# A change to a kernel

A Trainium2 kernel in Tile. Each change is traced through the code before it is run; then its result is given, and at the end why.

## The inputs

From the reference program:

~~~python
kernel_name = 'mk_xattn_seq_d2_seqx_r4_93c8c7'
~~~

The reference program's inputs, by name, type and shape:

~~~text
x: float32 [4, 512, 320]
ctx_768: float32 [4, 1601, 192]
L0_xattn_n1_g: float32 [320]
L0_xattn_n1_b: float32 [320]
L0_xattn_q1: float32 [320, 320]
L0_xattn_k1: float32 [320, 320]
L0_xattn_v1: float32 [320, 320]
L0_xattn_o1_w: float32 [320, 320]
L0_xattn_o1_b: float32 [320]
L0_xattn_n2_g: float32 [320]
L0_xattn_n2_b: float32 [320]
L0_xattn_q2: float32 [320, 320]
L0_xattn_k2: float32 [192, 320]
L0_xattn_v2: float32 [192, 320]
L0_xattn_o2_w: float32 [320, 320]
L0_xattn_o2_b: float32 [320]
L0_xattn_n3_g: float32 [320]
L0_xattn_n3_b: float32 [320]
L0_xattn_ff_w1: float32 [320, 2560]
L0_xattn_ff_b1: float32 [2560]
L0_xattn_ff_w2: float32 [1280, 320]
L0_xattn_ff_b2: float32 [320]
L1_xattn_n1_g: float32 [320]
L1_xattn_n1_b: float32 [320]
L1_xattn_q1: float32 [320, 320]
L1_xattn_k1: float32 [320, 320]
L1_xattn_v1: float32 [320, 320]
L1_xattn_o1_w: float32 [320, 320]
L1_xattn_o1_b: float32 [320]
L1_xattn_n2_g: float32 [320]
L1_xattn_n2_b: float32 [320]
L1_xattn_q2: float32 [320, 320]
L1_xattn_k2: float32 [192, 320]
L1_xattn_v2: float32 [192, 320]
L1_xattn_o2_w: float32 [320, 320]
L1_xattn_o2_b: float32 [320]
L1_xattn_n3_g: float32 [320]
L1_xattn_n3_b: float32 [320]
L1_xattn_ff_w1: float32 [320, 2560]
L1_xattn_ff_b1: float32 [2560]
L1_xattn_ff_w2: float32 [1280, 320]
L1_xattn_ff_b2: float32 [320]
~~~

## The kernel

This version passes the check below. Parts that the changes do not touch are left out, as marked.

~~~python
from collections import deque
from contextlib import ExitStack
import concourse.bass as bass
import concourse.tile as tile
from concourse import mybir
from concourse.masks import make_identity
from concourse._compat import with_exitstack
F32 = mybir.dt.float32
F32R = mybir.dt.float32r
I32 = mybir.dt.int32
AF = mybir.ActivationFunctionType
ALU = mybir.AluOpType
AX = mybir.AxisListType
PSUM = bass.MemoryType.PSUM
B, N, D = 4, 512, 320
S2, CTX = 1601, 192
H, DH = 20, 16
FF = 4 * D
L = 2
EPS = 1e-5
P = 128
NQ = N // P
G, HG = 5, 4
GD = HG * DH
SLOT = 32
GT = GD // SLOT
VW = DH + 1
NC2 = (S2 + P - 1) // P
DK = [(0, 0, 112), (1, 112, 112), (2, 224, 96)]
CK = [(0, 0, 96), (1, 96, 96)]
KB = CTX // 32
QT = (NC2 - 1) * 32
TAIL = S2 - 4 * QT
PIECE = (QT + 32) // 4
NHC = FF // P
AHEAD = 8
PARTS = [(0, 2 * HG), (2 * HG, H)]
FK = [(0, 0, P), (1, P, P)]
REST = D - 2 * P
NAMES = (
# ... lines 41 to 43 left out
    def __init__(self):
        self.at = {"PE": 0.0, "ACT": 0.0, "DVE": 0.0}
        self.free = [i * 1e-6 for i in range(8)]
        self.ready = [0.0] * 8
        self.bank_of = {}
        self.tiles = {}
        self.mode = None
        self.opens = {}
    def first(self):
        i = min(range(8), key=lambda i: self.free[i])
        assert self.free[i] < 1e8, self.bank_of
        return i
    def give(self, i, t):
        self.bank_of = {n: k for n, k in self.bank_of.items() if k != i}
        self.bank_of[t.tensor.name] = i
        self.opens[i] = self.free[i]
        self.free[i] = 1e9
    def unread(self, t):
        b = self.bank_of[t.tensor.name]
        self.free[b] = self.ready[b]
# ... lines 64 to 98 left out
def slices(n, k):
    out, at = [], 0
    for i in range(k):
        w = n // k + (i < n % k)
        out.append((at, w))
        at += w
    return out
@with_exitstack
def kernel_body(ctx: ExitStack, tc: tile.TileContext, x, context, ws, out):
    nc = tc.nc
    dma = nc.sync.dma_start
    const = ctx.enter_context(tc.tile_pool(name="const", bufs=1))
    wpool = ctx.enter_context(tc.tile_pool(name="weights", bufs=1))
    one = ctx.enter_context(tc.tile_pool(name="one", bufs=1))
    two = ctx.enter_context(tc.tile_pool(name="two", bufs=2))
    three = ctx.enter_context(tc.tile_pool(name="three", bufs=3))
    dram = ctx.enter_context(tc.tile_pool(name="dram", bufs=1, space=bass.MemoryType.DRAM))
    ps = ctx.enter_context(tc.tile_pool(name="ps", bufs=1, space=PSUM))
    pace_of = Pace()
    see = pace_of.see
    def bank(name, shape=(P, 512)):
        i = pace_of.first()
        t = ps.tile(list(shape), F32, tag=f"bank{i}", name=name)
        pace_of.give(i, t)
        return t
    ctx.enter_context(tc.manual_schedule())
    ident = const.tile([P, P], F32, name="ident")
    make_identity(nc, ident)
    mvs = [const.tile([P, 6, 2], F32, name=f"mv{i}") for i in range(2)]
    for mv in mvs:
        nc.gpsimd.memset(mv[:, NQ:], 1.0)
    columns_of = const.tile([P, NC2 * H * VW + SLOT - VW], F32, name="vals")
    nc.gpsimd.memset(columns_of, 1.0)
    vals = columns_of[:, : NC2 * H * VW].rearrange("p (c h w) -> p c h w", h=H, w=VW)
    nmax = [const.tile([P, (HG + 1) * NQ], F32, name=f"nmax{i}") for i in range(2)]
    for nm in nmax:
        nc.gpsimd.memset(nm[:, HG * NQ :], 0.0)
    kbuf = [const.tile([P, 4 * QT + P], F32, name=f"kT{i}") for i in range(4)]
    qbuf = [const.tile([P, 2, 2, N // 2], F32, name=f"q{i}") for i in range(5)]
    mrows = [const.tile([P, N], F32, name=f"m{i}") for i in range(2)]
    for m in mrows:
        nc.gpsimd.memset(m, 0.0)
    units_of = const.tile([P, P], F32, name="units")
# ... lines 142 to 145 left out
    xrows = [const.tile([P, NQ * D + W3 - D], F32, name=f"x{b}") for b in range(B)]
# ... lines 147 to 150 left out
    def load_x(b):
        src = x[b].rearrange("(c p) d -> p c d", p=P)
        def part(t):
            dma(out=xs[b][:, t], in_=src[:, t])
            loaded[b] = clock["round"] if t == NQ - 1 else 1 << 30
        return [lambda t=t: part(t) for t in range(NQ)]
    wself = wpool.tile([P, 9 * D], F32, name="wself")
    wq1, wk1, wv1 = (wself[:, i * 3 * D : (i + 1) * 3 * D].rearrange("p (k d) -> p k d", d=D) for i in range(3))
    wo = wpool.tile([P, 3, D], F32, name="wo")
    w1 = wpool.tile([P, 2, 2 * FF], F32, name="w1")
# ... lines 161 to 165 left out
    w1r = wpool.tile([P, FF], F32, name="w1r")
    w2 = wpool.tile([P, NHC, D], F32, name="w2")
# ... lines 168 to 175 left out
    own = const.tile([P, 7, N], F32, name="pr")
# ... lines 177 to 182 left out
    def place():
        these = places[at_place["kind"]]
        at_place["i"] = (at_place["i"] + 1) % len(these)
        return these[at_place["i"]]
    b1 = wpool.tile([P, 2 * NHC], F32, name="b1")
    brow = [wpool.tile([P, D], F32, name=f"brow{i}") for i in range(2)]
    lng = [wpool.tile([P, 3], F32, name=f"lng{i}") for i in range(3)]
    lnb = [wpool.tile([P, 3], F32, name=f"lnb{i}") for i in range(3)]
    loads = deque()
    def now(fs):
        for f in fs:
            f()
    def load_rows(t, w, chunks):
        return [lambda k=k, at=at, n=n: dma(out=t[:n, k, :], in_=w[at : at + n, :]) for k, at, n in chunks]
    def load_columns(t, v, chunks):
        with nc.allow_non_contiguous_dma(reason="a vector's elements go to partitions"):
            for k, at, n in chunks:
                dma(out=t[:n, k : k + 1], in_=v[at : at + n].rearrange("(p o) -> p o", o=1))
    def load_row(t, v):
        dma(out=t, in_=v.rearrange("(o d) -> o d", o=1).to_broadcast([P, D]))
    def load_bias(l, i):
        if i > 2:
            l, i = l + 1, i - 3
        if l < L:
            load_row(brow[(3 * l + i) % 2], ws[l][("o1_b", "o2_b", "ff_b2")[i]])
    def load_norm(l, i):
        for t, v in ((lng[i], ws[l][f"n{i + 1}_g"]), (lnb[i], ws[l][f"n{i + 1}_b"])):
            load_columns(t, v, FK if i == 2 else DK)
            if i == 2:
                for half in range(2):
                    load_columns(t[half * REST :], v, [(2, 2 * P, REST)])
    def load_self(l):
        return [lambda: load_norm(l, 0)] + [
            f for t, n in ((wq1, "q1"), (wk1, "k1"), (wv1, "v1")) for f in load_rows(t, ws[l][n], DK)
        ]
    def load_out(l, name):
        return load_rows(wo, ws[l][name], DK)
    def load_cross(l):
        def quarter(t, n, i):
            dma(out=t[i * 32 : (i + 1) * 32], in_=ws[l][n].rearrange("(k p) d -> p k d", p=32))
        return (
            [lambda: load_norm(l, 1)]
            + load_rows(wq2, ws[l]["q2"], DK)
            + load_rows(wv2, ws[l]["v2"], CK)
            + [lambda t=t, n=n, i=i: quarter(t, n, i) for t, n in ((wk_q, "k2"), (wv_q, "v2")) for i in range(4)]
        )
    def load_ff(l):
        def small():
            load_norm(l, 2)
            with nc.allow_non_contiguous_dma(reason="a vector's elements go to partitions"):
                dma(out=b1, in_=ws[l]["ff_b1"].rearrange("(c p) -> p c", p=P))
        return [small]
    def load_first(l):
        def last_rows(half):
            dma(
                out=w1r[half * REST : (half + 1) * REST, :],
                in_=ws[l]["ff_w1"][2 * P :, half * FF : (half + 1) * FF],
            )
# ... lines 241 to 251 left out
    class Unit:
        def __init__(self, l, kind, b, g):
            self.l, self.kind, self.b, self.g = l, kind, b, g
            self.cross = kind == "cross"
            self.nkeys = S2 if self.cross else N
            self.nch = (self.nkeys + P - 1) // P
            self.cols = [c * P for c in range(self.nch)]
            if self.cross:
                self.cols = [c % 4 * QT + c // 4 * P for c in range(self.nch - 1)] + [4 * QT]
            self.keyed = False
            self.slots = []
# ... lines 263 to 266 left out
            self.valued = 0
            self.steps = 2 * self.nch if kind != "ff" else 2 * NHC + NQ
            self.before = self.other = None
            self.early = False
            self.own = {}
            self.pairs = self.hT = self.q = self.kvT = None
    units = []
    for l in range(L):
# ... lines 275 to 286 left out
    for i, u in enumerate(attn):
        u.n = i
        u.before = attn[i - 1] if i else None
        u.m = (i % (2 * B * G)) % (B * G)
        u.early = u.cross and u.m == 0
        if u.cross:
            u.kT, u.k0 = kbuf[(1, 2, 0, 3)[u.m % 4]], 0
            u.other = attn[i - (6 if u.m == 1 else 3 if u.m == 2 else 4)] if u.m else None
        else:
            part = u.m % 4 if u.m < B * G - 1 else 0
            u.kT, u.k0 = (kbuf[0], part * N) if part < 3 else (kbuf[2], 0)
            u.other = attn[i - 3] if u.m == B * G - 1 else attn[i - 4] if u.m > 3 or u.m == 3 and u.l else None
        u.qbuf = qbuf[4 if u.early else i % 4]
        u.mrow = mrows[i % 2]
    chains = {n: deque() for n in ("divide", "over", "project", "slots", "norm", "context", "early", "proj", "values")}
    clock = {"round": 0, "credit": 0.0, "lights": 0, "slots": 0, "tiles": None}
    ALIKE = ("project", "early", "proj", "values")
    LIGHT = 0.01
    stage = [0] * B
    start = {"on": True}
    def step_bank(shape, name):
        return bank(name, shape)
    def warm(n):
        ps = step_bank([P, 512], "wps")
        for _ in range(n):
            see(nc.tensor.matmul(ps[:, : 4 * P], lhsT=ident, rhs=fill, start=True, stop=True))
        pace_of.unread(ps)
    def yes():
        return True
    def add(chain, cost, f, due, ready=yes, soon=yes):
        chains[chain].append((cost if isinstance(cost, tuple) else (cost,), due, ready, soon, f))
    def late_by(n):
        if clock["tiles"] is None or sum(chains[n][0][0]) < 0.1:
            return 0
        return 0 if (n in ALIKE) == clock["tiles"] else 3
    def pick():
        heads = [
            (q[0][1] + late_by(n), n)
            for n, q in chains.items()
            if q and q[0][2]() and q[0][3]() and (q[0][0][0] != LIGHT or clock["lights"])
        ]
        return min(heads)[1] if heads else None
    def run(chain):
        costs, _, ready, _, f = chains[chain].popleft()
        assert ready(), chain
        f()
        clock["credit"] -= sum(costs)
    def pace():
        todo = []
        for q in chains.values():
            due = 1 << 30
            for costs, d, *_ in reversed(q):
                due = min(due, d)
                todo.append((due, sum(costs)))
        most = total = 0.0
        for due, cost in sorted(todo):
            total += cost
            most = max(most, total / max(1, due - clock["round"]))
        return most
    def next_cost():
        name = pick()
        return None if name is None else sum(chains[name][0][0])
    def tick():
        clock["round"] += 1
        clock["credit"] = max(-2.0, min(4.0, clock["credit"] + pace()))
    def steps(beside, lights=1):
        tick()
        clock["lights"], clock["slots"] = lights, 4
        clock["tiles"] = True if beside is None else None
        done = 0
        while True:
            name = pick()
            if name is None:
                break
            cost = sum(chains[name][0][0])
            if cost >= 0.1:
                share = (2.2, 1.1) if beside else (9.0, 9.0) if beside is False else (0.5, 0.75, 1.5)
                least = cost * share[done] if done < len(share) else 3.0
                if clock["credit"] < (3.0 if beside is False else least):
                    break
                done += 1
                if clock["tiles"] is not None:
                    clock["tiles"] = name in ALIKE
            run(name)
            if cost == LIGHT:
                clock["lights"] -= 1
            clock["slots"] -= name == "slots"
        clock["tiles"] = None
    def until(test, name):
        while not test():
            assert chains[name], name
            run(name)
    def guess_root(var):
        a, h, y = (two.tile([P, 3, 3], F32, tag=f"root{i}", name=f"root{i}")[:, :, :2] for i in range(3))
        z = two.tile([P, 6], F32, tag="root3", name="root3").rearrange("p (a b) -> p a b", b=2)
        see(nc.vector.tensor_scalar(a, var, EPS, None, ALU.add))
        see(nc.vector.tensor_scalar(
            z.bitcast(I32), a.bitcast(I32), 1, None, ALU.logical_shift_right
        ))
        see(nc.vector.tensor_scalar(y.bitcast(I32), z.bitcast(I32), -1, 0x5F3759DF, ALU.mult, ALU.add))
        eng = nc.vector if start["on"] else nc.gpsimd
        eng.tensor_scalar(h, a, -0.5, None, ALU.mult)
        return h, y, z
    def better_root(h, y, z):
        eng = nc.vector if start["on"] else nc.gpsimd
        eng.tensor_tensor(z, y, y, ALU.mult)
        eng.tensor_tensor(z, z, h, ALU.mult)
        if start["on"]:
            eng.scalar_tensor_tensor(y, z, 1.5, y, ALU.add, ALU.mult)
            return
        eng.tensor_scalar(z, z, 1.5, None, ALU.add)
        eng.tensor_tensor(y, y, z, ALU.mult)
    hn_used = []
    readers = []
    def may_overwrite():
        return len(readers) < 2 or readers[-2]()
    def add_norm(l, b, i, put, done, due):
        xb = xs[b]
        s = {}
        def stats(t):
            if t == 0:
                hn_used.append(b)
                mvs.reverse()
                s["mv"] = mvs[0]
            st = three.tile([P, 6], F32, tag="st6", name="st6")
            see(nc.vector.bn_stats(st, xb[:, t, :]))
            see(nc.vector.bn_aggr(s["mv"][:, t, :], st))
        def root(step):
            if step == 0:
                s["root"] = guess_root(s["mv"][:, :, 1])
                s["rstd"] = [s["root"][1][:, t // 2, t % 2 : t % 2 + 1] for t in range(NQ)]
            for _ in range(step + 1):
                better_root(*s["root"])
            s["round"] = clock["round"]
        def normalise(t):
            if t == 0:
                s["hn"] = one.tile([P, NQ, D + REST], F32, tag="hn", name="hn")
# ... lines 424 to 438 left out
        def turn(k, at, n):
            if k == 0:
                s["hT"] = two.tile([P, 3, N], F32, tag="hT", name="hT")
# ... lines 442 to 483 left out
    CGRP = [(c0, min(2, NC2 - c0)) for c0 in range(0, NC2, 2)]
# ... lines 485 to 499 left out
    saved = [dram.tile([P, KB, QT + 32], F32, name=f"ctxT{b}") for b in range(B)]
    saved_tail = [dram.tile([CK[0][2], 2, TAIL], F32, name=f"tail{b}") for b in range(B)]
    outs_of = [dram.tile([G, P, N], F32, name=f"outs{b}") for b in range(B)]
    one_over = [dram.tile([H, N], F32, name=f"over{b}") for b in range(B)]
    def add_context(l, b, put, due, free):
        s = {}
        def tiles():
            s["cT"] = one.tile([P, KB, QT + 32], F32, tag="ctxT", name="ctxT")
            s["tail"] = one.tile([CK[0][2], 2, TAIL], F32, tag="tail", name="tail")
        def later(n):
            return lambda: clock["round"] >= s["round"] + n
        def load(k):
            if k == 0:
                tiles()
                dma(out=s["tail"], in_=saved_tail[b])
            dma(out=s["cT"][:, k : k + 2, :], in_=saved[b][:, k : k + 2, :])
            s["round"] = clock["round"]
        def save(k):
            dma(out=saved[b][:, k, :], in_=s["cT"][:, k, :])
            s["round"] = clock["round"]
# ... lines 520 to 524 left out
        def turn(i):
            if i == 0:
                tiles()
            c0, n = CGRP[i]
            t, _ = ctx_in.pop((b, i))
            for c in range(n):
                at = (c0 + c) * 32
                see(nc.vector.transpose(s["cT"][:, :, at : at + 32], t[:, c, :]))
            if i + 2 < len(CGRP):
                load_context(b, i + 2)
            if i + 1 == len(CGRP):
                s["last"] = t
        def tail():
            ps = step_bank([P, 2, P], "cps")
            for k, at, w in CK:
                see(nc.tensor.transpose(ps[:w, k, :TAIL], s["last"][:TAIL, 0, at : at + w], ident[:TAIL, :TAIL]))
            w = CK[0][2]
            see(nc.scalar.copy(s["tail"], ps[:w, :, :TAIL]))
            s["round"] = clock["round"]
            put(s)
        for i in range(len(CGRP)):
            add(
                "context", LIGHT, lambda i=i: turn(i), due - 2 * (len(CGRP) - i), free if i == 0 else yes,
                lambda i=i: clock["round"] >= ctx_in[b, i][1] + 4,
            )
# ... lines 550 to 553 left out
    def lead(u):
        if u.i == 0:
            return 0
        return units[u.i - (AHEAD - 1 if u.early else 2 if u.m == 0 else 1)].start
    def tiles_of(n):
        return [(f, min(SLOT, n - f)) for f in range(0, n, SLOT)]
    held = {"open": 0}
    def split(x, high):
        eng = nc.vector if start["on"] else nc.gpsimd
        eng.tensor_scalar(high.bitcast(F32R), x, 1.0, None, ALU.mult)
        eng.tensor_tensor(x, x, high, ALU.subtract)
    def rows_of(t, s):
        return t.rearrange("(r s) n -> s r n", s=2)[s]
# ... lines 567 to 569 left out
    def room(kind):
        n = asked[kind] - 2
        return n < 0 or len(sent[kind]) > n and clock["round"] >= sent[kind][n] + 3
    def empty(kind, left):
        while len(groups[kind]) > left:
            g = groups[kind].popleft()
            while g:
                g.popleft()()
    def stages(kind="stage"):
        empty(kind, 1)
        asked[kind] += 1
        if kind == "kstage":
            kstage.reverse()
            return kstage[0]
        if start["on"]:
            t = mine[6 - asked[kind]].rearrange("p (e n) -> p e n", e=2)
        else:
            t = two.tile([P, 2, N // 2], F32, tag="stage", name="stage")
        return [t[:, e] for e in range(2)] + [t]
    def slots_soon(us, fs, name, kind="stage"):
        fs = list(fs)
        done = fs.pop()
        def last():
            done()
            sent[kind].append(clock["round"])
            for u in us:
                setattr(u, name, -9 if start["on"] else clock["round"])
        group = deque(fs + [last])
        groups[kind].append(group)
        for u in us:
# ... lines 600 to 604 left out
    def ready_at(r):
        return lambda: clock["slots"] > 0 and clock["round"] >= r
    def add_proj(u):
        wq, wk = wq2 if u.cross else wq1, wk1
        chain = "early" if u.early else "proj"
        due = lead(u) - (6 if u.cross else 10)
        keys_due, apart = (
            (units[u.i - 4].start, 8) if u.early else (lead(u) - 5, 3) if u.m == 1 else (due - 10, 4)
        ) if u.cross else (due, 0)
        tiles = [
# ... lines 615 to 623 left out
        if u.g == 0:
            last = units[u.before.i - u.before.g] if u.before else None
            def free():
                return last is None or last.made["kv" if last.cross else "k"] == G and last.vmade[1] == last.nch
            if u.cross and not u.early:
                add_context(u.l, u.b, lambda s: u.own.update(kv=s["cT"], tail=s["tail"]), keys_due - 3 * apart - 2, free)
            def hold_context():
                until(lambda: "kv" in u.own, "context")
                u.kvT = u.own["kv"]
            def hold():
                until(lambda: "h" in u.own, "norm")
                u.hT = u.own["h"]
                if not u.cross:
                    u.kvT = u.own["h"]
# ... lines 638 to 664 left out
            def move(i):
                queue = (nc.sync, nc.scalar)[i] if start["on"] else nc.sync
                rows = both[i * GD : (i + 1) * GD].rearrange("r e (o n) -> r o (e n)", o=1)
                queue.dma_start(
                    out=u.qbuf[:, i].rearrange("p e n -> p (e n)"),
                    in_=rows.to_broadcast([GD, 2, N]),
                )
# ... lines 672 to 689 left out
            def move(i):
                queue = (nc.sync, nc.scalar)[i] if start["on"] else nc.sync
                queue.dma_start(
                    out=u.kT[:, u.k0 + i * w : u.k0 + (i + 1) * w],
                    in_=both[i * GD : (i + 1) * GD],
                )
# ... lines 696 to 705 left out
        def keys_of_context(i):
# ... lines 707 to 724 left out
            def move(v, at, where, tail):
                part = both[where : where + GD]
                if tail:
                    to = v.kT[:, 4 * QT :].rearrange("p (a w) -> p a w", a=4)
                    dma(out=to, in_=part[:, :, :, QT - at :])
                    return
                full = v.kT[:, : 4 * QT].rearrange("p (a w) -> p a w", a=4)
                w = min(PIECE, QT - at)
                dma(out=full[:, :, at : at + w], in_=part[:, :, :, :w])
# ... lines 734 to 736 left out
            ]
            last = i + 1 == len(pieces)
            if last:
                fs.append(lambda: first.made.update(kv=first.made["kv"] + len(mates)))
                for v in mates:
                    v.keyed = True
            slots_soon(mates, fs, "kwhen" if last else "kpart", "kstage")
        def unread():
            return u.n < 4 or u.early or attn[u.n - 4].scored == attn[u.n - 4].nch
        def free():
            return all(v.other is None or v.other.scored == v.other.nch for v in mates or [u])
        def add_queries():
            if u.g == 0 and u.cross:
                add(chain, 0.0, hold, due - 4, yes, lambda: "h" in u.own)
            for part in range(parts):
                add(chain, (0.05 + 0.427 / parts,) * 3, lambda part=part: queries(part), units[u.i - 4].start if u.early else due - 2, unread)
        if not u.cross:
            if u.i:
# ... lines 755 to 758 left out
        else:
            for i in range(len(pieces) if mates else 0):
                after = (3 - i) * apart if len(pieces) == 4 else (1 - i) * 2 * apart
                add(chain, 1.1, lambda i=i: keys_of_context(i), keys_due - after, free, lambda: room("kstage"))
            add_queries()
    def add_values(u):
        tail_k = CK if u.cross else DK
        wv = wv2 if u.cross else wv1
        def values(i, c):
            h0, h1 = PARTS[i]
            w = (h1 - h0) * DH
            ps = step_bank([P, 512], "vps")
            r = TAIL if u.cross else P
            source = u.own["tail"] if u.cross else u.kvT
            at = 0 if u.cross else c * P
            for k, _, n in tail_k:
                for f, m in tiles_of(r):
                    see(nc.tensor.matmul(
                        ps[f : f + m, :w],
                        lhsT=source[:n, k, at + f : at + f + m],
                        rhs=wv[:n, k, h0 * DH : h1 * DH],
                        start=(k == 0),
                        stop=(k == len(tail_k) - 1),
                    ))
            see(nc.scalar.copy(vals[:r, c, h0:h1, 0:DH], ps[:r, :w].rearrange("p (h d) -> p h d", d=DH)))
            u.vmade[i] += 1
# ... lines 785 to 803 left out
        for i, g in enumerate((0, 2)):
            user = attn[u.n - (4, 1)[i]] if u.n else None
            w = (PARTS[i][1] - PARTS[i][0]) * DH
            def free(c, user=user):
                return u.kvT is not None and (user is None or user.valued > min(c, user.nch - 1))
            for s in range((NC2 - 1) // 4 if u.cross else 0):
                add(
                    "values", 0.2 + w / 100, lambda i=i, s=s: values_of_context(i, s),
                    units[u.i + g].start + (4 * s - 12 if i else 8 * s), lambda s=s, free=free: free(4 * s + 3),
                )
            for c in (NC2 - 1,) if u.cross else range(u.nch):
                add(
                    "values", 0.15 + w / 600 * len(tail_k), lambda i=i, c=c: values(i, c),
                    units[u.i + g].start + 2 * c, lambda c=c, free=free: free(c),
                )
    def max_pairs(u):
# ... lines 820 to 824 left out
        u.pm = two.tile([P, NQ, HG, ns], F32, tag="pm", name="pm") if ns > 1 else None
        def passes(heads, outs, t, keys):
            def one_pass(e):
                for j, out in zip(heads, outs):
                    rows = slice(j * SLOT, (j + 1) * SLOT)
                    see(nc.tensor.matmul(
                        out,
                        lhsT=u.q[rows, t // 2, e, t % 2 * P : (t % 2 + 1) * P].bitcast(F32R),
                        rhs=u.kT[rows, keys].bitcast(F32R),
                        start=(e == 0),
                        stop=(e == 1),
                    ))
            return [lambda e=e: one_pass(e) for e in range(2)]
        def full_two(heads, t, s):
            pss = [bank("sps") for _ in heads]
            if ns == 1:
                to = u.nm.rearrange("p (j t) -> p j t", t=NQ)[:, :, t]
            else:
                to = u.pm[:, t, :, s]
            def reduce():
                for j, ps in zip(heads, pss):
                    see(nc.vector.tensor_reduce(to[:, j : j + 1], ps, AX.X, ALU.max, negate=(ns == 1)))
            keys = slice(u.k0 + s * 512, u.k0 + (s + 1) * 512)
            return passes(heads, pss, t, keys), reduce
        def rest_two(heads):
            w = rest + rest % 2
            pss = [bank("sps") for _ in heads]
            todo = [
                f
                for t in range(NQ)
                for f in passes(
                    heads, [ps[:, t * w : (t + 1) * w] for ps in pss], t, slice(u.nkeys - w, u.nkeys),
                )
            ]
            def reduce():
                for j, ps in zip(heads, pss):
                    see(nc.vector.tensor_reduce(
                        u.pm[:, :, j, full], ps[:, : NQ * w].rearrange("p (t w) -> p t w", w=w), AX.X, ALU.max
                    ))
            return todo, reduce
        pairs = [
            deque([lambda heads=heads, t=t, s=s: full_two(heads, t, s)] for s in range(full) for t in range(NQ))
            for heads in ((2, 3), (0, 1))
        ]
        if rest:
            for q, heads in zip(pairs, ((2, 3), (0, 1))):
                q.append([lambda heads=heads: rest_two(heads)])
        return pairs
    def max_reduce(u):
        if u.pm is not None:
            see(nc.vector.tensor_reduce(
                u.nm.rearrange("p (j t) -> p t j", t=NQ), u.pm, AX.X, ALU.max, negate=True
            ))
    def max_end(u):
        room = two.tile([P, SLOT + 2 * NQ], F32, tag="nm2", name="nm2")
        both = room[:, :SLOT]
        turned = two.tile([P, SLOT], F32, tag="turned", name="turned")
        high, low = (both.rearrange("p (j e t) -> p e j t", j=HG, e=2)[:, e] for e in range(2))
        nm = u.nm.rearrange("p (j t) -> p j t", t=NQ)
        apart = room.rearrange("p (j e t) -> p e j t", j=HG + 1, e=2)[:, 0]
        see(nc.vector.tensor_scalar(apart.bitcast(F32R), u.nmax, 1.0, None, ALU.mult))
        see(nc.vector.tensor_tensor(low, nm, high, ALU.subtract))
        see(nc.vector.transpose(turned, both))
        to = u.mrow.rearrange("(n s) (t i r) -> s i n t r", s=DH, t=NQ, r=SLOT)[0]
        for i in range(P // SLOT):
            queue = (nc.sync, nc.scalar)[i % 2] if start["on"] else nc.sync
            queue.dma_start(out=to[i], in_=turned[i * SLOT : (i + 1) * SLOT, :])
    def add_finish(u):
        now = clock["round"]
        def turn():
            dma(out=outs_of[u.b][u.g], in_=u.o)
            if u.g == G - 1:
                divide()
        def divide():
            s = {"round": clock["round"]}
            room = one.tile([P, N], F32, tag="oturn", name="oturn")
            w = N // 4
            rows = outs_of[u.b].rearrange("g (j s) n -> (g j) s n", s=SLOT)
            def then(n, f, cost=0.0, ready=yes):
                def g():
                    f()
                    s["round"] = clock["round"]
                add("over", cost, g, now - 20, ready, lambda: clock["round"] >= s["round"] + n)
            def load(k, at, n):
                if k == 0:
                    held["open"] += 1
                    s["aT"] = one.tile([P, 3, N], F32, tag="aT", name="aT")
                dma(out=s["aT"][:n, k, :], in_=rows[at // DH : (at + n) // DH, :DH, :])
            def times(k, n):
                nc.gpsimd.tensor_tensor(s["aT"][:n, k, :], s["aT"][:n, k, :], room[:n], ALU.mult)
            def spread(k, at, n):
                dma(
                    out=room[:n],
                    in_=one_over[u.b][at // DH : (at + n) // DH].rearrange("h (o n) -> h o n", o=1).to_broadcast(
                        [n // DH, DH, N]
                    ),
                )
            each = one_over[u.b].rearrange("h (q w) -> (h q) w", w=w)
            then(3, lambda: dma(out=room[: 4 * H, :w], in_=rows[:, DH, :].rearrange("h (q w) -> h q w", w=w)))
            for k, at, n in DK:
                then(1, lambda k=k, at=at, n=n: load(k, at, n), 0.0, (lambda: not held["open"]) if k == 0 else yes)
                if k == 0:
                    then(2, lambda: see(nc.vector.reciprocal(room[: 4 * H, :w], room[: 4 * H, :w])), LIGHT)
                    then(1, lambda: dma(out=each, in_=room[: 4 * H, :w]))
            for k, at, n in DK:
                then(3 if k == 0 else 1, lambda k=k, at=at, n=n: spread(k, at, n))
                then(2, lambda k=k, n=n: times(k, n))
            then(1, lambda: end(s["aT"]))
        def project(aT, t, part):
            cols = slice(part * D // 2, (part + 1) * D // 2)
            ps = step_bank([P, 512], "ops")
            for k, at, n in DK:
                for f, m in tiles_of(P):
                    see(nc.tensor.matmul(
                        ps[f : f + m, : D // 2],
                        lhsT=aT[:n, k, t * P + f : t * P + f + m],
                        rhs=wo[:n, k, cols],
                        start=(k == 0),
                        stop=(k == 2),
                    ))
            see(nc.vector.tensor_tensor(xs[u.b][:, t, cols], ps[:, : D // 2], xs[u.b][:, t, cols], ALU.add))
        def end(aT):
            now = clock["round"]
            for t in range(NQ):
                for part in range(2):
                    add(
                        "project", (0.317,) * 3, lambda t=t, part=part: project(aT, t, part),
                        now + 6 + u.nch * t + u.nch // 2 * part, yes, lambda: clock["round"] >= now + 3,
                    )
            add("project", 0.0, done, now + 6 + u.nch * NQ)
        def done():
            held["open"] -= 1
            after(u)
        add("divide", 0.0, turn, now - 20, yes, lambda: clock["round"] >= now + 3)
    late = []
    def flush():
        for f in late:
            f()
        late.clear()
    def round_of(scores, maxima):
        todo = [f() for f in scores] + [f() for f in maxima]
        for i in range(max((len(passes) for passes, _ in todo), default=0)):
            for passes, _ in todo:
                if i < len(passes):
                    passes[i]()
        for _, then in todo:
            then()
    def main(u, give, nxt):
        pr = {}
        if at_place["kind"] != u.kind:
            at_place.update(kind=u.kind, i=min(at_place["i"], len(mine) - 1))
        def score(c, j):
            r = min(P, u.nkeys - c * P)
            rows = slice(j * SLOT, (j + 1) * SLOT)
            st = bank("st")
            keys = u.kT[rows, u.k0 + u.cols[c] : u.k0 + u.cols[c] + r].bitcast(F32R)
            def product(e):
                see(nc.tensor.matmul(st[:r, :], lhsT=keys, rhs=u.q[rows, :, e].bitcast(F32R), start=(e == 0), stop=False))
            def less_maximum():
                see(nc.tensor.matmul(
                    st[:r, :],
                    lhsT=units_of[rows, :r].bitcast(F32R),
                    rhs=u.mrow[rows, :].bitcast(F32R),
                    start=False,
                    stop=True,
                ))
            def exponential():
                p = place()
                see(nc.scalar.activation(p[:r], st[:r], AF.Exp))
                pr[c, j] = p
            return [lambda: product(0), lambda: product(1), less_maximum], exponential
        last = nxt is None or nxt.kind == "ff"
        def values(c):
            if u.g in (0, 2):
                until(lambda: units[u.i - u.g].vmade[u.g // 2] > c, "values")
            ps = bank("av")
            r = min(P, u.nkeys - c * P)
            for j in range(HG):
                head = (c * H + u.g * HG + j) * VW
                see(nc.tensor.matmul(
                    ps[j * SLOT : (j + 1) * SLOT, :],
                    lhsT=columns_of[:r, head : head + SLOT],
                    rhs=pr.pop((c, j))[:r, :],
                    start=True,
                    stop=True,
                ))
            u.valued = c + 1
            if c == 0:
                u.o = three.tile([P, N], F32, tag="o", name="o")
                see((nc.vector.tensor_copy if last else nc.scalar.copy)(u.o, ps))
            elif last:
                see(nc.vector.tensor_tensor(u.o, ps, u.o, ALU.add))
            else:
                vo = place()
                see(nc.scalar.copy(vo, ps))
                nc.gpsimd.tensor_tensor(u.o, u.o, vo, ALU.add)
            if u.valued == u.nch:
                add_finish(u)
        for c in range(u.nch):
            extra = []
            if last:
                round_of([lambda j=j: score(c, j) for j in range(HG)], [])
                tick()
            else:
                for odd in range(2):
                    if odd:
                        tick()
                    pair, rounds = give(2 * c + odd)
                    extra += rounds
                    round_of([lambda j=j: score(c, j) for j in ((2, 3) if odd else (0, 1))], pair)
            u.scored = c + 1
            if extra:
                round_of([], extra[0])
            flush()
            late.append(lambda c=c: values(c))
            steps(None, 1 if extra or c == u.nch - 1 else 3)
            for i, e in enumerate(extra[1:]):
                if i and next_cost() is not None:
                    run(pick())
                round_of([], e)
            if not last and c == u.nch - 3:
                max_reduce(nxt)
                max_end(nxt)
            if loads:
                loads.popleft()()
    ff_read = []
    norms = deque(u for u in units if u.g == 0)
    def add_norms(i):
        while norms and norms[0].i <= i + (1 if norms[0].kind == "ff" else AHEAD + 1 if norms[0].early else 6):
            u = norms.popleft()
            if u.kind == "ff":
                add_norm(u.l, u.b, 2, lambda t, u=u: setattr(u, "hT", t), lambda u=u: u in ff_read, u.start - 4)
            else:
                def done(u=u):
                    return u.made["q"] == G and (u.cross or u.made["k"] == G and u.vmade[1] == u.nch)
                due = lead(u) - 10
                add_norm(u.l, u.b, int(u.cross), lambda t, u=u: u.own.update(h=t), done, due)
    def ff_main(u, give, nxt):
        done = 0
        def beside(room, n):
            nonlocal done
            if room:
                for extra in give(done, True)[1]:
                    round_of([], extra)
            done += n
            if done == u.steps - 1 and nxt is not None and nxt.kind != "ff":
                max_reduce(nxt)
                max_end(nxt)
            steps(True)
            for _ in range(n - 1):
                steps(False)
        hc = one.tile([P, 5, N], F32, tag="ctxT", name="hid")
        hid = [hc[:, i, :] for i in range(5)]
        def full(c, pss, ahead):
            for i, ps in enumerate(pss):
                for k, at, n in FK:
                    see(nc.tensor.matmul(
                        ps,
                        lhsT=w1[:, k, i * FF + c * P : i * FF + (c + 1) * P],
                        rhs=u.hT[:, k, :],
                        start=ahead and k == 0,
                        stop=not ahead and k == 1,
                    ))
        def rests(c, pss, ahead):
            for e in range(2):
                for i, ps in enumerate(pss[e]):
                    rows = slice(i * REST, (i + 1) * REST)
                    see(nc.tensor.matmul(
                        ps,
                        lhsT=w1r[rows, (c + e) * P : (c + e + 1) * P],
                        rhs=u.hT[rows, 2, :],
                        start=ahead,
                        stop=not ahead,
                    ))
        def gate(c, pss):
            gl = mine[5 + c % 2]
            see(nc.scalar.activation(gl, pss[1], AF.Gelu, bias=b1[:, NHC + c : NHC + c + 1]))
            if c >= len(hid):
                hid.append(mine[c - 5])
            see(nc.vector.scalar_tensor_tensor(hid[c], pss[0], b1[:, c : c + 1], gl, ALU.add, ALU.mult))
        def banks():
            return [[bank("fps"), bank("fps")] for e in range(2)]
        pss = None
        for c in range(0, NHC, 2):
            ahead = pss is not None
            if not ahead:
                beside(True, 2)
                pss = banks()
            for e in range(2):
                if e or ahead:
                    beside(ahead and not e, 2)
                full(c + e, pss[e], not ahead)
            these, pss = pss, None
            if not ahead:
                rests(c, these, False)
                if c + 2 < NHC:
                    pss = banks()
                    rests(c + 2, pss, True)
            for e in range(2):
                gate(c + e, these[e])
        ff_read.append(u)
        for t in range(NQ):
            ps = bank("yps")
            for c in range(NHC):
                see(nc.tensor.matmul(
                    ps[:, :D],
                    lhsT=hid[c][:, t * P : (t + 1) * P],
                    rhs=w2[:, c, :],
                    start=(c == 0),
                    stop=(c == NHC - 1),
                ))
            see(nc.vector.tensor_tensor(xs[u.b][:, t, :], ps[:, :D], xs[u.b][:, t, :], ALU.add))
            if u.l == L - 1:
                dma(out=out[u.b, t * P : (t + 1) * P, :], in_=xs[u.b][:, t, :])
            beside(True, 1)
        after(u)
    EARLY = 7
    def before(u):
        if u.kind == "cross" and u.g == 1 and u.b + 1 < B or u.kind == "self" and u.m == EARLY - 2:
            b = u.b + 1 if u.cross else 0
            if u.l == 0:
                load_context(b, 0)
                load_context(b, 1)
        if u.kind == "ff" and u.b == 0 and u.l + 1 < L:
            loads.extend(load_self(u.l + 1))
        if u.kind == "cross" and u.m == B * G - 1:
            loads.extend(load_first(u.l))
        if u.kind == "self" and u.m == EARLY:
            add_context(u.l, 0, lambda s: units[u.i - u.m + B * G].own.update(kv=s["cT"], tail=s["tail"]), u.start + 36, yes)
    def after(u):
        stage[u.b] += 1
        if u.b == B - 1:
            load_bias(u.l, ("self", "cross", "ff").index(u.kind) + 2)
            if u.kind == "self":
                loads.extend(load_out(u.l, "o2_w"))
            if u.kind == "cross" and u.l + 1 < L:
                loads.extend(load_out(u.l + 1, "o1_w"))
            if u.l + 1 < L:
                if u.kind == "ff":
                    loads.extend(load_cross(u.l + 1))
                    loads.extend(load_ff(u.l + 1))
    def left(v):
        return sum(map(len, v.pairs))
    def at_hand(v):
        return not (v.qwhen is None or v.kwhen is None) and clock["round"] >= max(v.qwhen, v.kwhen) + 3
    def at_once(v):
        chain = "early" if v.early else "proj"
        until(lambda: v.q is not None and v.keyed, chain)
        for group in v.slots:
            while group:
                group.popleft()()
    def giver(u):
        ahead, coming = [], []
        for v in units[u.i + 1 : u.i + AHEAD + 1]:
            if v.kind == "ff":
                break
            coming.append(v)
            if v.i <= u.i + 2 and (v.i == u.i + 1 or u.kind != "ff" or units[u.i + 1].kind == "self") or v.early:
                ahead.append(v)
                if v.pairs is None:
                    v.pairs = max_pairs(v)
        owed = 0.0
        last = clock["round"]
        def give(h, alone=False):
            nonlocal owed, last
            rounds = []
            went = clock["round"] - last if alone else 1
            last = clock["round"]
            total = 0
            most = 0.0
            urgent = None
            for v in coming:
                if v not in ahead:
                    total += v.steps
                    continue
                total += left(v)
                rest = v.start - (7 if alone else 4) - clock["round"]
                if rest > 0:
                    most = max(most, (total - rest * (not alone)) / (2 * rest))
                if left(v) and (rest == 1 or alone and rest < 1):
                    urgent = urgent or v
                    owed = max(owed, 1.0 if alone and rest > -4 else (left(v) + 1) // 2)
            owed += most * went if total else 0.0
            while owed >= 1.0 and any(left(v) for v in ahead) and not (alone and rounds and rest > -4):
                hand = [v for v in ahead if left(v) and all(v.pairs) and at_hand(v)]
                v = hand[0] if hand else next(v for v in ahead if left(v))
                if not hand and v.start - 4 - clock["round"] > 1:
                    break
                if u.kind == "self" and ahead[-1].early and urgent is None:
                    v = ahead[-1]
                    if v not in hand:
                        break
                at_once(v)
                rounds.append([f for q in v.pairs if q for f in q.popleft()])
                owed -= 1.0
            owed = min(owed, 2.0)
            for v in ahead:
                mine = v.pairs[h % 2]
                if mine and not alone and at_hand(v):
                    return mine.popleft(), rounds
            return [], rounds
        return give
    now(load_x(0))
    now(load_self(0))
    load_bias(0, 0)
    load_bias(0, 1)
    add_norms(0)
    add_proj(units[0])
    warm(5)
    until(lambda: not chains["proj"], "proj")
    add_proj(units[1])
    add_values(units[0])
    add_proj(units[2])
    first = units[0]
    first.pairs = max_pairs(first)
    for chain in ("proj", "proj") + ("values",) * 2:
        run(chain)
    for chain in (None, "values", "values", None):
        round_of([], first.pairs[0].popleft() + first.pairs[1].popleft())
        if chain:
            run(chain)
    run("proj")
    max_reduce(first)
    max_end(first)
    now(load_x(1))
    loads.extend(load_x(2))
# ... lines 1251 to 1259 left out
    for i, u in enumerate(units):
        nxt = units[i + 1] if i + 1 < len(units) else None
        before(u)
        if u.kind == "ff":
# ... lines 1264 to 1268 left out
        for k in (3, AHEAD):
            v = units[i + k] if i + k < len(units) else None
            if v is not None and v.kind != "ff" and v.early == (k == AHEAD):
                add_proj(v)
                if v.g == 0:
                    add_values(v)
        (ff_main if u.kind == "ff" else main)(u, giver(u), nxt)
_INS = ["x", "ctx_768"] + [f"L{l}_xattn_{n}" for l in range(L) for n in NAMES]
def kernel(**inputs):
# ... lines 1278 to 1284 left out
    for name in _INS:
        a = _np.ascontiguousarray(inputs[name])
        arrays[f"in_{name}_dram"] = a
        args[name] = nc.dram_tensor(
            f"in_{name}_dram", a.shape, _mybir.dt.from_np(a.dtype), kind="ExternalInput"
        ).ap()
    y = nc.dram_tensor("out_0_dram", (B, N, D), F32, kind="ExternalOutput").ap()
# ... lines 1292 to 1297 left out
~~~

## The check

Each version is built for the chip and then run in the instruction-level simulator with its race detector on. The run must end, and the outputs must be finite and agree with the reference within bounds. A version can fail by a data race, a semaphore race, a deadlock, NaN or inf, wrong values, a read of memory that it has not written, or a refusal by the build. The simulator fills memory that was never written with NaN and refuses most reads of bytes that still belong to an earlier tile. Tile gives a tile its slot at its first write; tiles of one tag take their slots in the order in which the code first writes them, while other ready work may be reordered; a deadlock over slots is found when the kernel is built.

## Change 1, to the kernel above

~~~diff
--- before.py
+++ after.py
@@ -1035,14 +1035,19 @@
             u.scored = c + 1
             if extra:
                 round_of([], extra[0])
+            ends = not last and c == u.nch - 3
+            early = ends and not any(nxt.pairs) and len(extra) < 2
             flush()
+            if early:
+                max_reduce(nxt)
+                max_end(nxt)
             late.append(lambda c=c: values(c))
             steps(None, 1 if extra or c == u.nch - 1 else 3)
             for i, e in enumerate(extra[1:]):
                 if i and next_cost() is not None:
                     run(pick())
                 round_of([], e)
-            if not last and c == u.nch - 3:
+            if ends and not early:
                 max_reduce(nxt)
                 max_end(nxt)
             if loads:
~~~

### Trace

1. The diff, in order.
 - Hunk a adds two Python booleans in `main`, `ends` and `early`. They read `nxt.pairs`, `extra`, `c` and `u.nch`.
 - Hunk b adds a second call site for `max_reduce(nxt)` and `max_end(nxt)`, after `flush()` and before `late.append` and `steps`. It touches `u.pm`, `u.nm`, tags `nm2` and `turned` (pool `two`, 2 bufs), and `nxt.mrow`.
 - Hunk c runs the old call site only under `ends and not early`.

2. Are the names defined? `ends` is false when `last`, that is when `nxt` is None or "ff", so `nxt.pairs` is never read for those. Otherwise `giver(u)` takes `v.i == u.i + 1` into `ahead` and runs `if v.pairs is None: v.pairs = max_pairs(v)`. `extra = []` is set on every trip. The local `early` is distinct from the attribute `u.early`. All are defined.

3. Is the call made exactly once? `ends` holds at one trip: c = 1 for a self unit (nch 4), c = 10 for a cross unit (nch 13). There `early` and `ends and not early` exclude each other, so it runs once.

4. Can the reduction run before all the maxima are traced? `not any(nxt.pairs)` needs both deques empty. An emptied item went one of two ways.
 - It came back as `mine.popleft()`, which is `pair`. `round_of([...], pair)` traces its matmuls and its `then()` reduce inside the `odd` loop, before this point.
 - It went into `rounds`, hence `extra`. With `len(extra) < 2` the only entry is `extra[0]`, traced by `round_of([], extra[0])` above the new call. With two or more entries the old site is used, after `extra[1:]`.
 For a cross `nxt`, nkeys 1601 also leaves a remainder; `q.append([... rest_two(heads)])` puts it in the same deques, so it is counted. For a self `nxt` at c = 1, ordinary `give` in `main(u)` pops at most two of the four items per deque by then. `early` is therefore true only where look-ahead had taken the rest; otherwise the old path runs. No maximum is missed.

5. Does `max_end` overwrite an `mrow` still in use? `u.mrow = mrows[i % 2]`, so `nxt` takes the buffer of the unit before `u`. The remaining `less_maximum` matmuls of `u` (c = 2, 3 or 11, 12) read the other buffer. The earlier unit's scores were all traced in its own `main`; `late` holds only `values`, which read `pr` and `columns_of`. Tile orders the new DMA writes after those earlier PE reads, since program order still has the reads first.

6. Could `nm` be shared wrongly? The lines assigning `nm` and `nmax` to a unit lie in the left-out part of `max_pairs`. Look-ahead for u.i + 2 may already be writing its own maxima, but the move only brings `max_reduce(nxt)` and `max_end(nxt)` forward. The pieces between the two sites are `steps` and `extra[1:]`, the latter holding at most nothing when `early` is true. `steps` runs chains of projection, norm, context and division; none of the printed ones writes `pm` or `nm`. The values read are therefore the same at both sites.

7. Slots: `nm2`, `turned` and `pm` keep one use per unit in the same unit order. Each `nm2` tile is last read by `transpose(turned, both)`, and each `turned` by four DMAs. In `two`, a third tile waits for DMAs of two units earlier, which need nothing from the present one. The chain is PE maxima, DVE reduce, DVE transpose, DMA, then the PE scores of `nxt`, all forward in trace order. No cycle appears.

8. DVE neighbours: `flush()` before may end with a ScalarE copy and a GpSimd add of `u.o`; after the call come the DVE pieces of `steps`. `max_end` writes `apart` (first half-slots of j 0..4, 40 columns) and then `low`, so `both`'s 32 columns are fully written before the transpose. Tile sets the waits for DVE read-after-write here, which the Trainium skill says the pipeline drain alone does not make safe.

9. PSUM banks: the moved functions open no bank. Their `see` calls may shift `Pace` estimates (body of `see` left out), so `first()` may choose other banks. `assert self.free[i] < 1e8` depends on how many banks are open, and that count at each `bank` call is unchanged. A reused tag is ordered by Tile.

10. DMA issue: `start["on"]` picks the queue as before. The four DMAs now stand ahead of those from `steps` on SP. They wait for a transpose whose inputs are already traced, and later ones only wait longer. `clock["round"]` moves by `tick`, which is not moved, so the round tests hold as before.

11. Weighing: no fault is found. The riskiest new access is the earlier read of `pm`/`nm`, closed by `not any(nxt.pairs) and len(extra) < 2` with `round_of([], extra[0])` above it. Left over is the unseen `see`, which may steer bank choice. The forecast is that the version passes.

Verdict before the run: it passes the check (chance of passing: 91 in 100).

### Result

The version passed the check.

## Why change 1 passed

A near version read memory that it had not written, or went out of bounds:

~~~text
RuntimeError: Attempt to read data for sbuf tensor nmax1_89 (id: 11) accessed memory that's partially uninitialized
~~~

From that version to this one:

~~~diff
--- before.py
+++ after.py
@@ -1037,5 +1037,5 @@
                 round_of([], extra[0])
             ends = not last and c == u.nch - 3
-            early = ends and not any(nxt.pairs)
+            early = ends and not any(nxt.pairs) and len(extra) < 2
             flush()
             if early:
~~~

`nxt`'s maxima reach `nxt.nm` by two routes. A returned `pair` is traced in `round_of` within the `odd` loop. Items taken ahead go through `rounds` into `extra`; `extra[0]` is traced before the new call, but `extra[1:]` only after `steps`. The deques are popped when those rounds are formed, so `not any(nxt.pairs)` can hold while rounds are still untraced. `len(extra) < 2` closes that gap: with two or more rounds, the old call site below the `extra[1:]` loop is used.

The near version differs by that term alone and stopped on `nmax1_89`, "partially uninitialized". At start-up only the columns from `HG * NQ` of each `nmax` are memset; the others wait for the reductions. `max_end` reads the tensor through `u.nmax` and `nm`, so the reader is likely its first `tensor_scalar`. A unit with `ns == 1` reduces straight into `u.nm`, and there `max_reduce` does nothing; that fits a fault on `nmax` instead of `pm`. On later uses of the buffer the same early read would likely have met stale finite maxima (not run).

The rule, a read placed after its writers in trace order, comes from the code and the message.

The trace in hindsight. The forecast was right. Step 4 decided it, by separating `pair`, `extra[0]` and `extra[1:]`.

Step 7 is false where "`pm` keep one use per unit": the code has `if ns > 1 else None`, so a unit with `ns == 1` takes no `pm` tile. Step 8 is false in "first half-slots of j 0..4, 40 columns": `apart` takes 5 × 4 = 20 columns of the 40-column `room`, 16 of them inside `both`; `low` adds the other 16, so its finding that all 32 are written stands.

Steps 6 and 9 leaned on left-out lines: the assignment of `nm` and `nmax`, and the body of `see`. For the checked run, the pass shows that no shared `nm` made the outputs wrong and that no bank choice failed. It settles nothing about the chip.

To carry over. When a consumer is moved ahead of a loop that still issues deferred work, check that an emptied queue means the work was traced and not just popped into a list; here `extra[1:]` had to be counted too.
